# A change to a kernel

A Trainium2 kernel in raw Bass. Each change is traced through the code before it is run; then its result is given, and at the end why.

## The inputs

From the reference program:

~~~python
kernel_name = 'mk_seq_preln_d2_jaxref_r8_4417a1'
~~~

The reference program's inputs, by name, type and shape:

~~~text
L0_attn_x: float32 [2, 1024, 128]
L0_attn_ln1_g: float32 [2, 128]
L0_attn_ln1_b: float32 [2, 128]
L0_attn_ln2_g: float32 [2, 128]
L0_attn_ln2_b: float32 [2, 128]
L0_attn_wq: float32 [2, 128, 128]
L0_attn_bq: float32 [2, 128]
L0_attn_wk: float32 [2, 128, 128]
L0_attn_bk: float32 [2, 128]
L0_attn_wv: float32 [2, 128, 128]
L0_attn_bv: float32 [2, 128]
L0_attn_wo: float32 [2, 128, 128]
L0_attn_w1: float32 [2, 128, 512]
L0_attn_b1: float32 [2, 512]
L0_attn_w2: float32 [2, 512, 128]
L0_ffn_wqkv: float32 [2, 128, 1536]
L0_ffn_q_scale: float32 [2, 64]
L0_ffn_k_scale: float32 [2, 64]
L0_ffn_wo: float32 [2, 512, 128]
L0_ffn_ln_g: float32 [2, 128]
L0_ffn_ln_b: float32 [2, 128]
L0_ffn_w1: float32 [2, 128, 682]
L0_ffn_b1: float32 [2, 682]
L0_ffn_w2: float32 [2, 341, 128]
L0_ffn_b2: float32 [2, 128]
L1_attn_qkv_w: float32 [128, 384]
L1_attn_qkv_b: float32 [384]
L1_attn_rq_w: float32 [128, 32]
L1_attn_rq_b: float32 [32]
L1_attn_rkv_w: float32 [128, 64]
L1_attn_rkv_b: float32 [64]
L1_attn_rout_w: float32 [32, 128]
L1_attn_rout_b: float32 [128]
L1_attn_out_w: float32 [128, 128]
L1_attn_out_b: float32 [128]
L1_attn_gl_w: float32 [8, 1]
L1_attn_gr_w: float32 [8, 1]
L1_ffn_Wr: float32 [128, 64]
L1_ffn_br: float32 [64]
L1_ffn_Wup: float32 [64, 128, 32]
L1_ffn_bup: float32 [64, 32]
L1_ffn_Wgate: float32 [64, 128, 32]
L1_ffn_bgate: float32 [64, 32]
L1_ffn_Wdown: float32 [64, 32, 128]
L1_ffn_bdown: float32 [64, 128]
~~~

## The kernel

This version passes the check below. Parts that the changes do not touch are left out, as marked.

~~~python
from contextlib import ExitStack
import numpy as np
import concourse.bass as bass
from concourse import mybir
P = 128
T = 2048
SEQ = 1024
NB = T // SEQ
NT = T // P
TPS = SEQ // P
CH = 512
NCH = T // CH
# ... lines 13 to 33 left out
def build(nc, a, out):
    ctx = ExitStack()
    with ctx, nc.allow_non_contiguous_dma(reason="biases as columns, one element per partition"):
        def sb(name, shape, dt=F32, stack=ctx):
            return stack.enter_context(nc.sbuf_tensor(name, shape, dt))
        groups = {}
        def sems(phase, names, stack=ctx):
            if (phase, stack) not in groups:
                groups[phase, stack] = [stack.enter_context(nc.semaphore(f"{phase}_{n}")) for n in names.split()]
            return groups[phase, stack]
# ... lines 44 to 57 left out
        psb = ctx.enter_context(nc.psum_tensor("psb", [P, 8, CH], F32))
# ... lines 59 to 67 left out
        def cs(c):
            return slice(c * CH, (c + 1) * CH)
        loaded, turned, kept, made = sems("start", "loaded turned kept made")
        with ExitStack() as st:
            xtok = sb("xtok", [P, NT, P], stack=st)
            with nc.Block() as block:
                @block.sync
                def _(sp):
                    sp.dma_start(ident[:], a["c_ident"]).then_inc(loaded, 16)
                    sp.dma_start(xtok[:], a["L0_attn_x"].rearrange("b (n p) d -> p (b n) d", p=P)).then_inc(loaded, 16)
                @block.vector
                def _(dve):
                    dve.memset(ones_mean[:], 1.0 / P)
                    dve.memset(rowsel[:], 0.0).then_inc(made, 1)
                    dve.wait_ge(made, 1)
                    for c in range(NCH):
                        dve.memset(rowsel[32 * c:32 * c + 1, c, :], 1.0)
                    dve.memset(eps[:], EPS).then_inc(made, 1)
                    dve.wait_ge(loaded, 32)
                    dve.tensor_copy(identb[:], ident[:]).then_inc(made, 1)
                    for c in range(NCH):
                        dve.wait_ge(turned, c + 1)
                        dve.tensor_copy(X[:, cs(c)], bank[c]).then_inc(kept, 1)
                @block.tensor
                def _(pe):
                    pe.wait_ge(loaded, 32)
                    for c in range(NCH):
                        for j in range(4):
                            last = pe.transpose(psb[:, c, j * P:(j + 1) * P], xtok[:, 4 * c + j, :], ident[:])
                        last.then_inc(turned, 1)
            clear([loaded, turned, kept, made])
        def layer_norm(tag, src, dst, gain=None, bias=None, loads=None, shift=False, add=None):
            g = loaded, moved, mean_rdy, centred, squared, var_rdy, std_rdy, inv, spread, scaled, normed = sems(
                f"norm{'even' if int(tag[1:]) % 2 == 0 else 'odd'}",
                "loaded moved mean_rdy centred squared var_rdy std_rdy inv spread scaled normed")
            HALF = P // 2
            with ExitStack() as st:
# ... lines 105 to 111 left out
                with nc.Block() as block:
                    if loads is not None:
                        @block.sync
                        def _(sp):
                            total[0] = loads(sp, loaded)
                            sp.wait_ge(loaded, total[0])
                    @block.vector
                    def _(dve):
# ... lines 120 to 133 left out
                        for c in range(NCH):
                            dve.wait_ge(spread, c + 1)
                            if gain is None:
                                dve.tensor_tensor(dst[:, cs(c)], xc[:, cs(c)], bank[c], ALU.mult).then_inc(scaled, 1)
                            else:
                                dve.scalar_tensor_tensor(out=dst[:, cs(c)], in0=xc[:, cs(c)], scalar=gain, in1=bank[c],
                                                         op0=ALU.mult, op1=ALU.mult).then_inc(scaled, 1)
                    @block.scalar
                    def _(act):
                        if shift:
                            for c in range(NCH):
                                o = c * CH + (1 if c * CH % SEQ == 0 else 0)
                                act.activation(hs[HALF:P, o:(c + 1) * CH], src[HALF:P, o - 1:(c + 1) * CH - 1], ACT.Copy).then_inc(moved, 1)
                        for c in range(NCH):
                            act.wait_ge(centred, c + 1)
                            act.activation(sq[:, cs(c)], xc[:, cs(c)], ACT.Square).then_inc(squared, 1)
                        act.wait_ge(var_rdy, 1)
                        act.activation(rstd[:], psb[:, 4, 0:NT], ACT.Sqrt, bias=eps[:, 0:1]).then_inc(std_rdy, 1)
                        if gain is not None:
                            for c in range(NCH):
                                act.wait_ge(scaled, c + 1)
                                act.activation(dst[:, cs(c)], dst[:, cs(c)], ACT.Identity, bias=bias).then_inc(normed, 1)
# ... lines 156 to 175 left out
        def project_add(tag, weights, sources, dst):
            g = summed, added = sems("project", "summed added")
            with nc.Block() as block:
                @block.tensor
                def _(pe):
                    for c in range(NCH):
                        for j, w in enumerate(weights):
                            last = pe.matmul(bank[c], w, sources[j][:, cs(c)], start=(j == 0), stop=(j == len(weights) - 1))
                        last.then_inc(summed, 1)
                @block.vector
                def _(dve):
                    for c in range(NCH):
                        dve.wait_ge(summed, c + 1)
                        dve.tensor_tensor(dst[:, cs(c)], dst[:, cs(c)], bank[c], ALU.add).then_inc(added, 1)
            clear(g)
        def attention(tag, kind, units, heads, width, scale, Q, K, V, q_heads, mask, result, bias):
            g = (ready, copied, staged, scored, maxed, shifted, exped, turned, kept, mixed, summed, inverted, normed,
                 back, stored, valued, out_kept, out_turned) = sems(
                "attention", "ready copied staged scored maxed shifted exped turned kept mixed summed inverted normed back "
# ... lines 195 to 202 left out
            with ExitStack() as st:
                qz = sb(f"{tag}_qz", [P, units, per, P], F32 if kind == "band" else F32R, stack=st)
                qt = sb(f"{tag}_qt", [P, units, P], stack=st) if kind == "heads" else None
                pr = sb(f"{tag}_pr", [P, 2, 2 * CH], stack=st)
                sh = sb(f"{tag}_sh", [P, 2, sets, keys], stack=st) if kind != "full" else None
                pt = sb(f"{tag}_pt", [P, 2, 2 * CH], stack=st)
# ... lines 209 to 244 left out
                with nc.Block() as block:
                    @block.gpsimd
                    def _(pool):
                        if kind == "band":
                            pool.memset(qz[:], 0.0).then_inc(ready, 1)
# ... lines 250 to 261 left out
                        def tile(n, first):
                            if kind == "heads":
                                pool.wait_ge(copied, n + 1)
                            for k in range(units):
                                if not first:
                                    pool.wait_ge(scored, (n - 1) * units + k + 1)
                                if kind == "full":
                                    last = pool.tensor_copy(qz[:, k, 0, :], Q[:, k, ds(n * P, P)])
                                elif kind == "band":
                                    v = qz[:, k, :, :].rearrange("p (b o) n -> p b o n", o=2)
                                    pool.tensor_copy(v[0:64, :, 0, :], Q[0:64, 2 * k:2 * k + 2, ds(n * P, P)]).then_inc(staged, 1)
                                    last = pool.tensor_copy(v[64:128, :, 1, :], Q[64:128, 2 * k:2 * k + 2, ds(n * P, P)])
                                else:
                                    last = pool.tensor_tensor(
                                        qz[:, k, :, :], qt[:, k, :].unsqueeze(1).broadcast_to([P, per, P]),
                                        q_heads.unsqueeze(2).broadcast_to([P, per, P]), ALU.mult)
                                last.then_inc(staged, 1)
                                if kind == "heads":
                                    if not first:
                                        pool.wait_ge(mixed, (n - 1) * units + k + 1)
# ... lines 282 to 288 left out
                    def _(pe):
                        def scores(n, k, U, early):
                            b = k % 2
                            pe.wait_ge(staged, (U + 1) * per_stage)
                            if not early:
                                pe.wait_ge(exped if kind == "full" else shifted, U - 1)
                            if kind == "full":
                                for c in range(2):
                                    for i in range(2):
                                        last = pe.matmul(psb[:, 2 * b + c, :], qz[:, k, 0, :],
                                                         K[i][:, k, ds((n // TPS) * SEQ + c * CH, CH)], start=(i == 0), stop=(i == 1))
                            else:
                                for c in range(2):
# ... lines 302 to 304 left out
                                    for h in range(2):
                                        kk = K[:, 2 * k + c, ds(n * P + 64, keys)] if kind == "band" else K[:, k, ds(n * P, keys)]
                                        last = pe.matmul(psb[:, 2 * b + c, h * keys:(h + 1) * keys], qz[:, k, 2 * c + h, :], kk,
                                                         start=False, stop=True, skip_group_check=True)
                            last.then_inc(scored, 1)
                        def turn(n, k, U, first):
                            pe.wait_ge(exped, U + 1)
# ... lines 312 to 316 left out
                            last.then_inc(turned, 1)
                        def mix(n, k, U):
# ... lines 319 to 339 left out
                            last.then_inc(mixed, 1)
                        def turn_back(n):
                            pe.wait_ge(normed, n + 1)
# ... lines 343 to 350 left out
                        def behind(n, k, U, first):
# ... lines 352 to 355 left out
                            if k == 1 and not first:
                                pe.wait_ge(out_kept if kind == "heads" else normed, n)
# ... lines 358 to 373 left out
                    def _(dve):
                        def shift(n, k, U, early):
                            b = k % 2
                            dve.wait_ge(scored, U + 1)
                            if kind == "full":
                                dve.tensor_reduce(mx[:, b, :], sview(b), AX, ALU.max).then_inc(maxed, 1)
                                dve.wait_ge(maxed, U + 1)
                                if not early:
                                    dve.wait_ge(exped, U - 1)
# ... lines 383 to 385 left out
                            dve.tensor_reduce(m, sview(b), AX, ALU.max).then_inc(maxed, 1)
                            dve.wait_ge(maxed, U + 1)
                            if not early:
                                dve.wait_ge(exped, U - 1)
# ... lines 390 to 395 left out
                        def total(n, k, U, first):
                            if kind == "band":
                                if k == 0 and not first:
                                    dve.wait_ge(normed, n)
                                dve.wait_ge(exped, U + 1)
                                dve.tensor_reduce(su[:, k * per:(k + 1) * per], pview(k % 2), AX, ALU.add).then_inc(summed, 1)
                        def norm(n):
                            if kind == "heads":
# ... lines 404 to 407 left out
                                dve.reciprocal(su[:, :].rearrange("p (k h) -> p k h", h=per), sums).then_inc(inverted, 1)
                                dve.wait_ge(inverted, n + 1)
                                dve.tensor_tensor(osb[:, :].rearrange("p (k h w) -> p k h w", h=per, w=width), o,
                                                  su[:, :].rearrange("p (k h) -> p k h", h=per).unsqueeze(3).broadcast_to([P, units, per, width]),
                                                  ALU.mult).then_inc(normed, 1)
                                return
                            dve.wait_ge(mixed, (n + 1) * units)
# ... lines 415 to 417 left out
                            dve.reciprocal(su[:], o[:, :, width] if ones else su[:]).then_inc(inverted, 1)
                            dve.wait_ge(inverted, n + 1)
                            dve.tensor_tensor(osb[:, :].rearrange("p (h w) -> p h w", w=width), o[:, :, 0:width],
                                              su[:].unsqueeze(2).broadcast_to([P, heads, width]), ALU.mult).then_inc(normed, 1)
# ... lines 422 to 428 left out
                    def _(act):
                        def keep(n, k, U, first):
# ... lines 431 to 435 left out
                            act.wait_ge(turned, U + 1)
                            if not (first and k < 2):
                                act.wait_ge(mixed, U - 1)
                            act.activation(pt[:, k % 2, :], psb[:, 4:6, :].rearrange("p a n -> p (a n)"), ACT.Copy).then_inc(kept, 1)
                        def exp(n, k, U, early):
                            b = k % 2
                            act.wait_ge(shifted, U + 1)
                            if not early:
                                act.wait_ge(turned, U - 1)
                                if kind == "band":
                                    act.wait_ge(summed, U - 1)
                            if kind == "full":
                                act.activation(pview(b), sview(b), ACT.Exp, bias=nm[:, b, :], scale=scale).then_inc(exped, 1)
                            else:
                                act.activation(pview(b), sh[:, b, :, :], ACT.Exp, scale=scale).then_inc(exped, 1)
                        def keep_out(n):
                            act.wait_ge(mixed, (n + 1) * units)
# ... lines 453 to 456 left out
                                act.activation(result[:, :, ds(n * P, P)], bank[7].rearrange("p (j n) -> p j n", n=P), ACT.Copy).then_inc(stored, 1)
                            else:
                                act.activation(result[:, ds(n * P, P)], psb[:, 7, 0:P], ACT.Identity, bias=bias).then_inc(stored, 1)
                        def begin():
                            if kind == "band":
                                act.wait_ge(ready, 2)
                            elif kind == "heads":
                                act.wait_ge(ready, 1)
                        def fetch(n):
                            act.activation(qt[:], Q[:, :, ds(n * P, P)], ACT.Copy).then_inc(copied, 1)
                        def tile(n, first, last):
                            U = n * units
                            for k in range(units):
                                if kind == "heads" and k == 0 and not last:
                                    act.wait_ge(staged, (n + 1) * units)
                                    fetch(n + 1)
                                keep(n, k, U + k, first)
                                if k + 2 < units:
                                    exp(n, k + 2, U + k + 2, False)
                                elif not last:
                                    exp(n + 1, k + 2 - units, U + k + 2, False)
                                if kind != "heads" and k == 1 and not first:
                                    store(n - 1)
                        begin()
                        if kind == "heads":
                            fetch(0)
                        exp(0, 0, 0, True)
                        exp(0, 1, 1, True)
                        tile(0, True, False)
                        with act.Fori(1, NT - 1) as n:
                            tile(n, False, False)
                        tile(NT - 1, False, True)
                        if kind == "heads":
                            keep_out(NT - 1)
                        store(NT - 1)
                clear(g)
        def window_attention(tag, Q, K, V, VS, masks, prs, pt, scale):
            HW = SEQ // 2 // 64
            groups = [(b, half, j) for b in range(NB) for half in range(2) for j in range(4)]
# ... lines 496 to 504 stand in the diff
                nm = sb(f"{tag}_nm", [P, 2, HW], stack=st)
                su = sb(f"{tag}_su", [P, 2, HW], stack=st)
                rs = sb(f"{tag}_rs", [P, 2, HW], stack=st)
                def first_token(n):
                    b, half, j = groups[n]
                    return b * SEQ + half * CH
# ... lines 511 to 536 stand in the diff
                            b, half, j = groups[n]
                            t = first_token(n)
                            if n >= 2:
                                pe.wait_ge(exped, n - 1)
# ... lines 541 to 547 stand in the diff
                                                 K[:, j, o:o + P], start=False, stop=True, skip_group_check=True)
                            last.then_inc(scored, 1)
                        def turn(n):
                            pe.wait_ge(scaled, n + 1)
                            for a2, kept in enumerate((kept_a, kept_v)):
                                if n:
                                    pe.wait_ge(kept, n)
                                for w in range(4):
                                    last = pe.transpose(psb[:, 4 + a2, w * P:(w + 1) * P], prs[n % NP][:, 4 * a2 + w, :], ident[:])
                                last.then_inc(turned, 1)
                        def mix(n):
                            b, half, j = groups[n]
                            t = first_token(n)
                            pe.wait_ge(kept_a, n + 1)
                            pe.wait_ge(kept_v, n + 1)
                            if n >= 2:
                                pe.wait_ge(normed, n - 1)
                            for w in range(HW):
                                tile, odd = divmod(t // 64 + w, 2)
                                v = V if odd else VS
                                for h in range(2):
                                    last = pe.matmul(psb[64 * h:64 * h + 64, 6 + n % 2, w * 64:(w + 1) * 64], v[:, tile, 2 * j + h, :],
                                                     pt[:, n % 2, w, 64 * h:64 * h + 64], start=True, stop=True, skip_group_check=True)
                            last.then_inc(mixed, 1)
                        scores(0)
                        scores(1)
                        for n in range(NG):
                            if n + 2 < NG:
                                scores(n + 2)
                            if n:
                                mix(n - 1)
                            turn(n)
                        mix(NG - 1)
                    @block.vector
                    def _(dve):
                        def top(n):
                            dve.wait_ge(scored, n + 1)
                            dve.tensor_reduce(mx[:, n % 2, :], sview(n), AX, ALU.max).then_inc(maxed, 1)
                            dve.wait_ge(maxed, n + 1)
                            if n >= 2:
                                dve.wait_ge(exped, n - 1)
                            dve.tensor_scalar(nm[:, n % 2, :], mx[:, n % 2, :], -scale, None, ALU.mult).then_inc(negated, 1)
                        def invert(n):
                            dve.wait_ge(exped, n + 1)
                            if n >= 2:
                                dve.wait_ge(scaled, n - 1)
                            dve.reciprocal(rs[:, n % 2, :], su[:, n % 2, :]).then_inc(inverted, 1)
                        def keep(n):
                            dve.wait_ge(turned, 2 * n + 2)
                            if n >= 2:
                                dve.wait_ge(mixed, n - 1)
                            dve.tensor_copy(pt[:, n % 2, 4:8, :], bank[5].rearrange("p (w n) -> p w n", n=P)).then_inc(kept_v, 1)
                        def put(n):
                            j = groups[n][2]
                            t = first_token(n)
                            dve.wait_ge(mixed, n + 1)
                            dve.tensor_copy(Q[:, j, t:t + CH], bank[6 + n % 2]).then_inc(normed, 1)
                        top(0)
                        top(1)
                        for n in range(NG):
# ... lines 608 to 610 left out
                            if n + 2 < NG:
# ... lines 612 to 614 left out
                        keep(NG - 1)
                        put(NG - 1)
                    @block.scalar
                    def _(act):
                        def exp(n):
                            act.wait_ge(negated, n + 1)
                            if n >= NP:
                                act.wait_ge(turned, 2 * (n - NP) + 2)
                            if n >= 2:
                                act.wait_ge(inverted, n - 1)
# ... lines 625 to 627 left out
                            last.then_inc(exped, 1)
                        def keep(n):
                            act.wait_ge(turned, 2 * n + 1)
                            if n >= 2:
                                act.wait_ge(mixed, n - 1)
                            act.activation(pt[:, n % 2, 0:4, :], bank[4].rearrange("p (w n) -> p w n", n=P), ACT.Copy).then_inc(kept_a, 1)
                        exp(0)
                        for n in range(NG):
                            if n:
                                keep(n - 1)
                            if n + 1 < NG:
                                exp(n + 1)
                        keep(NG - 1)
# ... lines 641 to 644 left out
        with ExitStack() as st:
# ... lines 646 to 654 left out
            with nc.Fori(0, LAYERS) as l:
# ... lines 656 to 673 left out
                with ExitStack() as sa:
# ... lines 675 to 680 left out
                    g = q_rdy, k_rdy, q_out, k_out, q_upper, k_upper, q_rest, k_rest, v_rdy, v_out = sems(
                        "A1", "q_rdy k_rdy q_out k_out q_upper k_upper q_rest k_rest v_rdy v_out", st)
                    with ExitStack() as sc, nc.Block() as block:
                        qf = sb("A_qf", [P, 2, CH], stack=sc)
                        kf = sb("A_kf", [P, 2, CH], stack=sc)
                        @block.tensor
                        def _(pe):
                            for c in range(NCH):
                                for h in range(HEADS):
                                    n = 2 * c + h
                                    if c:
                                        pe.wait_ge(q_out, n - 1)
                                    pe.matmul(bank[h], wq[:, h, :, :].rearrange("p i d -> p (i d)"), XL[:, cs(c)], start=True, stop=True).then_inc(q_rdy, 1)
                                    if c:
                                        pe.wait_ge(k_out, n - 1)
                                    pe.matmul(bank[2 + h], wk[:, h, :, :].rearrange("p i d -> p (i d)"), XL[:, cs(c)], start=True, stop=True).then_inc(k_rdy, 1)
                                for j in range(4):
                                    last = pe.matmul(psb[:, 4 + c, j * P:(j + 1) * P], XL[:, (4 * c + j) * P:(4 * c + j + 1) * P],
                                                     wv[:], start=True, stop=True)
                                last.then_inc(v_rdy, 1)
                        @block.vector
                        def _(dve):
# ... lines 703 to 707 left out
                            for c in range(NCH):
                                o = (c * CH) % SEQ
                                for h in range(HEADS):
# ... lines 711 to 715 left out
                                    dve.scalar_tensor_tensor(out=qf[:, h, :], in0=bank[h], scalar=bq[:, h:h + 1],
                                                             in1=rot[:, o:o + CH], op0=ALU.add, op1=ALU.mult).then_inc(q_out, 1)
                                    dve.wait_ge(k_rdy, n + 1)
                                    dve.scalar_tensor_tensor(out=kf[:, h, :], in0=bank[2 + h], scalar=bk[:, h:h + 1],
                                                             in1=rot[:, o:o + CH], op0=ALU.add, op1=ALU.mult).then_inc(k_out, 1)
# ... lines 721 to 724 left out
                        def _(pool):
                            for n in range(2 * NCH):
                                c, h = divmod(n, 2)
                                pool.wait_ge(k_upper, n + 1)
                                pool.tensor_tensor(KL[:, h, cs(c)], kf[:, h, :], KH[:, h, cs(c)], ALU.subtract).then_inc(k_rest, 1)
                        @block.scalar
                        def _(act):
                            for c in range(NCH):
                                for h in range(HEADS):
                                    n = 2 * c + h
                                    act.wait_ge(q_out, n + 1)
                                    act.activation(QS[:, h, cs(c)], qf[:, h, :], ACT.Copy).then_inc(q_upper, 1)
                                    act.wait_ge(k_out, n + 1)
                                    act.activation(KH[:, h, cs(c)], kf[:, h, :], ACT.Copy).then_inc(k_upper, 1)
                                act.wait_ge(v_rdy, c + 1)
                                act.activation(V3[:, c * 8:(c + 1) * 8, 0:DH], bank[4 + c].rearrange("p (g w) -> p g w", w=DH),
                                               ACT.Copy).then_inc(v_out, 1)
# ... lines 742 to 745 left out
                g = hid_rdy, scaled, sig_rdy, hid_out, sum_rdy, added = sems("A4", "hid_rdy scaled sig_rdy hid_out sum_rdy added", st)
                with ExitStack() as sa, nc.Block() as block:
                    sg = sb("A_sg", [P, 2, CH], stack=sa)
                    hb = sb("A_hb", [P, 2, CH], stack=sa)
                    @block.tensor
                    def _(pe):
                        def down(u):
                            c, j = divmod(u, 4)
                            pe.wait_ge(hid_out, u + 1)
                            last = pe.matmul(bank[4 + c], w2[:, j, :], hb[:, u % 2, :], start=(j == 0), stop=(j == 3))
                            last.then_inc(sum_rdy, 1)
                        for u in range(4 * NCH):
                            c, j = divmod(u, 4)
                            if u >= 4:
                                pe.wait_ge(hid_out, u - 3)
                            pe.matmul(bank[u % 4], w1[:, j * P:(j + 1) * P], XL[:, cs(c)], start=True, stop=True).then_inc(hid_rdy, 1)
                            if u:
                                down(u - 1)
                        down(4 * NCH - 1)
                    @block.scalar
                    def _(act):
                        act.wait_ge(scaled, 1)
                        for u in range(4 * NCH):
                            act.wait_ge(hid_rdy, u + 1)
                            if u >= 2:
                                act.wait_ge(hid_out, u - 1)
                            act.activation(sg[:, u % 2, :], bank[u % 4], ACT.Sigmoid, bias=bhs[:, u % 4:u % 4 + 1],
                                           scale=1.702).then_inc(sig_rdy, 1)
                    @block.vector
                    def _(dve):
                        dve.tensor_scalar(bhs[:], bh[:], 1.702, None, ALU.mult).then_inc(scaled, 1)
                        def add(c):
                            dve.wait_ge(sum_rdy, 4 * c + 4)
                            dve.tensor_tensor(H[:, cs(c)], H[:, cs(c)], bank[4 + c], ALU.add).then_inc(added, 1)
                        for u in range(4 * NCH):
                            dve.wait_ge(sig_rdy, u + 1)
                            if u >= 2:
                                dve.wait_ge(sum_rdy, u - 1)
                            dve.scalar_tensor_tensor(out=hb[:, u % 2, :], in0=bank[u % 4], scalar=bh[:, u % 4:u % 4 + 1],
                                                     in1=sg[:, u % 2, :], op0=ALU.add, op1=ALU.mult).then_inc(hid_out, 1)
                            if u >= 5 and u % 4 == 1:
                                add(u // 4 - 1)
                        add(NCH - 1)
# ... lines 789 to 791 left out
        with ExitStack() as st:
# ... lines 793 to 801 left out
            mask = sb("F_mask", [P, 2, CH], BF16, stack=st)
# ... lines 803 to 809 left out
            def ffn_weights(l):
# ... lines 811 to 815 left out
                for i in range(2):
                    for j, (o, m) in enumerate(FFN_BLOCKS):
# ... lines 818 to 827 left out
            with nc.Fori(0, LAYERS) as l:
                with ExitStack() as sa:
# ... lines 830 to 833 left out
                    g = (loaded, moved, zeroed, staged, made, squared, v_kept, summed, rooted, inv, roped, unit, turned, q_kept, k_kept,
                         dstep, scaled, v_moved) = sems("F1", "loaded moved zeroed staged made squared v_kept summed rooted inv roped unit "
                                                        "turned q_kept k_kept dstep scaled v_moved", st)
                    with ExitStack() as sc, nc.Block() as block:
# ... lines 838 to 846 left out
                        def _(sp, l=l):
                            issue(sp, loaded, ffn_weights(l))
                            for n in range(NT):
                                sp.wait_ge(v_kept, n + 1)
                                if n + 1 < NT:
                                    sp.dma_start(VS[0:HALF, n + 1, :, :], V[HALF:P, n, :, :]).then_inc(v_moved, 16)
                                sp.dma_start(VS[HALF:P, n, :, :], V[0:HALF, n, :, :]).then_inc(v_moved, 16)
                            sp.wait_ge(loaded, 16 * FFN_LOADS)
                            sp.wait_ge(v_moved, 16 * (2 * NT - 1))
                        @block.gpsimd
                        def _(pool):
                            pool.memset(KT[:, :, 0:P], 0.0)
                            pool.memset(VS[0:HALF, 0, :, :], 0.0).then_inc(zeroed, 1)
# ... lines 860 to 872 left out
                        def _(pe):
                            def make(n, o, first):
                                pe.wait_ge(staged, n + 1)
# ... lines 876 to 883 left out
                            def turn(n, o, first):
# ... lines 885 to 890 left out
                                last.then_inc(turned, 1)
# ... lines 892 to 903 left out
                        def _(dve):
# ... lines 905 to 914 left out
                            last.then_inc(scaled, 1)
                            dve.wait_ge(scaled, 1)
                            def rope(n, o, first):
                                dve.wait_ge(squared, n + 1)
                                if not first:
                                    dve.wait_ge(turned, n - 1)
# ... lines 921 to 940 left out
                        def _(act):
# ... lines 942 to 944 left out
                            def stage(n, o):
                                act.activation(hst[:, o, :], hs[:, ds(n * P, P)], ACT.Copy).then_inc(staged, 1)
                            def tile(n, o, first, last):
# ... lines 948 to 952 left out
                                if not last:
                                    stage(n + 2, o)
                                act.wait_ge(summed, n + 1)
                                act.activation(rn[:, o, :], rn[:, o, :], ACT.Sqrt).then_inc(rooted, 1)
                            def keep(n):
                                act.wait_ge(turned, n + 1)
# ... lines 959 to 961 left out
                            stage(0, 0)
                            stage(1, 1)
                            act.wait_ge(zeroed, 1)
# ... lines 965 to 979 left out
                    window_attention("F2", QT, KT, V, VS, mask, [u.rearrange("p (w n) -> p w n", n=P) for u in (XL[:, 0:2 * CH], XL[:, 2 * CH:T])]
# ... lines 981 to 985 left out
                g = a_rdy, g_rdy, gelu_rdy, hid_out, sum_rdy, added = sems("F4", "a_rdy g_rdy gelu_rdy hid_out sum_rdy added", st)
                with ExitStack() as sa, nc.Block() as block:
                    gl = sb("F_gl", [P, 2, CH], stack=sa)
                    hb = sb("F_hb", [P, 2, CH], stack=sa)
# ... lines 990 to 1009 left out
                    def _(act):
                        for u in range(NU):
                            j = u % NJ
                            m = FFN_BLOCKS[j][1]
                            act.wait_ge(g_rdy, u + 1)
                            if u >= 2:
                                act.wait_ge(hid_out, u - 1)
                            act.activation(gl[0:m, u % 2, :], psb[0:m, 2 * (u % 2), :], ACT.Gelu, bias=bag[0:m, 3 + j:4 + j]).then_inc(gelu_rdy, 1)
# ... lines 1018 to 1039 left out
        with ExitStack() as st:
# ... lines 1041 to 1073 left out
            with ExitStack() as sa:
# ... lines 1075 to 1078 left out
                mask = sb("G_mask", [P, 2 * CH], BF16, stack=sa)
                g = loaded, picked, qk_rdy, qk_out, upper, rest, q_rdy, k_rdy, q_kept, k_kept, v_rdy, v_out, rq_rdy, rq_out, zeroed = sems(
                    "G1", "loaded picked qk_rdy qk_out upper rest q_rdy k_rdy q_kept k_kept v_rdy v_out rq_rdy rq_out zeroed", st)
                with ExitStack() as sc, nc.Block() as block:
                    mraw = sb("G_mraw", [P, 2 * CH], stack=sc)
                    repr_ = sb("G_repr", [P, 4, NU * P], F32R, stack=sc)
                    qk = sb("G_qk", [P, 2, 2, CH], stack=sc)
                    hi = sb("G_hi", [P, 2, 2, CH], F32R, stack=sc)
                    lo = sb("G_lo", [P, 2, 2, CH], F32R, stack=sc)
                    @block.sync
                    def _(sp):
                        sp.dma_start(mraw[:], a["c_local"]).then_inc(loaded, 16)
                    @block.tensor
                    def _(pe):
# ... lines 1093 to 1107 left out
                        def repeat(c):
                            pe.wait_ge(upper, 2 * c + 2)
                            pe.wait_ge(rest, 2 * c + 2)
                            for u in range(NU):
                                n = NU * c + u
                                for i, (kept, rdy) in enumerate(((q_kept, q_rdy), (k_kept, k_rdy))):
# ... lines 1114 to 1125 left out
                    def _(dve):
# ... lines 1127 to 1130 left out
                        def keep(c):
                            for u in range(NU):
                                n = NU * c + u
                                dve.wait_ge(k_rdy, n + 1)
                                dve.tensor_copy(KX[:, u, P + c * CH:P + (c + 1) * CH], bank[6 + n % 2]).then_inc(k_kept, 1)
# ... lines 1136 to 1149 left out
                    def _(pool):
                        pool.memset(V[:, 0:P], 0.0).then_inc(zeroed, 1)
                        for c in range(NCH):
                            for i in range(2):
                                pool.wait_ge(upper, 2 * c + i + 1)
                                if c >= 2:
                                    pool.wait_ge(q_rdy, NU * (c - 1))
                                    pool.wait_ge(k_rdy, NU * (c - 1))
                                pool.tensor_tensor(lo[:, c % 2, i, :], qk[:, c % 2, i, :], hi[:, c % 2, i, :], ALU.subtract).then_inc(rest, 1)
                    @block.scalar
                    def _(act):
# ... lines 1161 to 1166 left out
                        for c in range(NCH):
# ... lines 1168 to 1175 left out
                            act.activation(V[:, P + c * CH:P + (c + 1) * CH], bank[3], ACT.Copy).then_inc(v_out, 1)
# ... lines 1177 to 1181 left out
            g = (loaded, dstep, pooled, proj, keyed, valued, scored, shifted, exped, turned, kept, mixed, normed, back) = sems(
                "G3", "loaded dstep pooled proj keyed valued scored shifted exped turned kept mixed normed back", st)
            with ExitStack() as sa, nc.Block() as block:
# ... lines 1185 to 1198 left out
                def _(sp):
                    sp.dma_start(mraw[:], a["c_latent"]).then_inc(loaded, 16)
                @block.vector
                def _(dve):
# ... lines 1203 to 1218 left out
                    for b in range(NB):
                        dve.wait_ge(scored, b + 1)
# ... lines 1221 to 1223 left out
                        dve.wait_ge(exped, b + 1)
                        step(dve.tensor_reduce(sm[:], pr[:, :, :, :].rearrange("p t h n -> p (t h) n"), AX, ALU.add))
                        step(dve.reciprocal(sm[:], sm[:]))
                        for i in range(4):
                            dve.wait_ge(turned, 4 * b + i + 1)
                            dve.tensor_copy(pt[:, 4 * i:4 * i + 4, :], bank[4 + i % 2].rearrange("p (j n) -> p j n", n=P)).then_inc(kept, 1)
                        dve.wait_ge(mixed, b + 1)
                        dve.tensor_tensor(on[:, :, :].rearrange("p t (h d) -> p (t h) d", d=DH),
                                          psb[:, 6, 0:TPS * LD].rearrange("p (g d) -> p g d", d=DH),
                                          sm[:].unsqueeze(2).broadcast_to([P, TPS * LH, DH]), ALU.mult).then_inc(normed, 1)
# ... lines 1234 to 1240 left out
                def _(pe):
# ... lines 1242 to 1249 left out
                    for b in range(NB):
# ... lines 1251 to 1257 left out
                        last.then_inc(scored, 1)
                        pe.wait_ge(exped, b + 1)
                        pe.wait_ge(valued, 2)
                        for i in range(4):
# ... lines 1262 to 1269 left out
                            last.then_inc(turned, 1)
# ... lines 1271 to 1273 left out
                        last.then_inc(mixed, 1)
                        pe.wait_ge(normed, b + 1)
# ... lines 1276 to 1279 left out
                def _(act):
                    for b in range(NB):
                        act.wait_ge(shifted, b + 1)
                        if b:
                            act.wait_ge(turned, 4 * b)
                            act.wait_ge(normed, b)
                        act.activation(pr[:, :, :, :].rearrange("p t h n -> p (t h n)"), sh[:, :, :, :].rearrange("p t h n -> p (t h n)"),
                                       ACT.Exp, scale=DH ** -0.5).then_inc(exped, 1)
            clear(g)
            g = rem_rdy, rem, gate_rdy, gate, diff, prod, mixd, out_rdy, added = sems("G4", "rem_rdy rem gate_rdy gate diff prod mixd out_rdy added", st)
# ... lines 1290 to 1294 left out
                def _(pe):
                    for c in range(NCH):
                        pe.matmul(bank[c], wrout[:], LO[:, cs(c)], start=True, stop=True).then_inc(rem_rdy, 1)
                    for c in range(NCH):
                        pe.wait_ge(rem, c + 1)
                        pe.matmul(bank[4 + c], GL[:], LT[:, cs(c)], start=True, stop=False)
                        pe.matmul(bank[4 + c], GR[:], R[:, cs(c)], start=False, stop=True).then_inc(gate_rdy, 1)
                    for c in range(NCH):
                        pe.wait_ge(mixd, c + 1)
                        pe.matmul(bank[c], wout[:], D[:, cs(c)], start=True, stop=True).then_inc(out_rdy, 1)
# ... lines 1305 to 1324 left out
                def _(act):
                    for c in range(NCH):
                        act.wait_ge(gate_rdy, c + 1)
                        act.activation(gt[:, cs(c)], bank[4 + c], ACT.Sigmoid).then_inc(gate, 1)
# ... lines 1329 to 1332 left out
        with ExitStack() as st:
# ... lines 1334 to 1361 left out
            g = (loaded, load0, load1, up_rdy, gate_rdy, silu, biased, gated, logit, rstep, exped, scored, turned, halved, kept,
                 compared, summed, turned_g, rowed, written, spread, less, tied, counted, chosen, denom, inverted, spread_d, upper,
                 weighted) = sems(
# ... lines 1365 to 1389 left out
            with ExitStack() as sa, nc.Block() as block:
# ... lines 1391 to 1407 left out
                def _(sp):
                    issue(sp, loaded, [(bd[:], a["L1_ffn_bdown"])] + down_weights(0, 0) + down_weights(1, 1))
                    def fetch(i):
                        for o in range(2):
                            sp.wait_ge(biased, (2 * i + o - 1) * NCH)
                            issue(sp, load[o], up_weights(2 * i + o, o))
                    with sp.Fori(1, PAIRS - 1) as i:
                        fetch(i)
                    sp.wait_ge(rowed, 1)
                    sp.dma_start(scratch.rearrange("(q e) -> q e", e=E), GT[:]).then_inc(written, 16)
                    sp.wait_ge(written, 16)
                    sp.dma_start(Gb[:], scratch.rearrange("(o n) -> o n", o=1).broadcast_to([P, T])).then_inc(spread, 16)
                    fetch(PAIRS - 1)
                    sp.wait_ge(loaded, 16 * 5)
                @block.tensor
                def _(pe):
# ... lines 1424 to 1441 left out
                    pe.wait_ge(scored, 1)
                    for t in range(NT):
                        last = pe.transpose(psb[0:E, 2 + t // 4, (t % 4) * P:(t % 4 + 1) * P], lg[:, t, :], ident[:])
                    last.then_inc(turned, 1)
# ... lines 1446 to 1469 left out
                    pe.wait_ge(inverted, 1)
                    for c in range(NCH):
                        pe.matmul(psb[0:E, c, :], rowsel[:, c, 0:E], FAB[:, 0, 0:CH], start=True, stop=True).then_inc(spread_d, 1)
                @block.scalar
                def _(act):
                    def unit(i, o, c, first):
                        u = (2 * i + o) * NCH + c
                        act.wait_ge(up_rdy, u + 1)
                        act.activation(hall[:, ds((2 * i + o) * T + c * CH, CH)], bank[6], ACT.Silu, bias=bu[:, o:o + 1]).then_inc(silu, 1)
# ... lines 1479 to 1487 left out
                    act.activation(lg, lg, ACT.Exp).then_inc(exped, 1)
# ... lines 1489 to 1497 left out
                def _(pool):
                    def pair(i):
                        for o in range(2):
                            for c in range(NCH):
                                u = (2 * i + o) * NCH + c
                                u8 = o * NCH + c
                                h = hall[:, ds((2 * i + o) * T + c * CH, CH)]
                                pool.wait_ge(biased, u + 1)
                                pool.wait_ge(silu, u + 1)
                                pool.tensor_tensor(tick[:, u8:u8 + 1], eps[:], eps[:], ALU.mult)
                                pool.tensor_tensor(h, h, tt[:, c % 2, :], ALU.mult).then_inc(gated, 1)
                    with pool.Fori(0, PAIRS) as i:
                        pair(i)
                @block.vector
                def _(dve):
# ... lines 1513 to 1520 left out
                    dve.wait_ge(exped, 1)
                    step(dve.tensor_reduce(m1[:], lg, AX, ALU.add))
                    step(dve.reciprocal(m1[:], m1[:]))
                    dve.tensor_tensor(lg, lg, m1[:].unsqueeze(2).broadcast_to([P, NT, E]), ALU.mult).then_inc(scored, 1)
                    dve.wait_ge(turned, 1)
# ... lines 1526 to 1598 left out
                    dve.reciprocal(FAB[:, 0, 0:CH], FAB[:, 0, 0:CH]).then_inc(inverted, 1)
# ... lines 1600 to 1609 left out
            g = (load0, load1, picked, fs_rdy, hid, down_n, added) = sems("M3", "load0 load1 picked fs_rdy hid down_n added", st)
# ... lines 1611 to 1615 left out
                def _(sp):
                    with sp.Fori(1, PAIRS) as i:
                        for o in range(2):
                            sp.wait_ge(down_n, (2 * i + o - 1) * NCH)
                            issue(sp, load[o], down_weights(2 * i + o, o))
# ... lines 1621 to 1647 left out
                def _(act):
                    def pair(i, first):
                        for o in range(2):
                            if not first:
                                act.wait_ge(load[o], i * NL * 16)
                                act.wait_ge(fs_rdy, (2 * i + o - 1) * NCH)
                            act.activation(selr[:, o, :], sel[:, o, :], ACT.Copy).then_inc(picked, 1)
                    pair(0, True)
                    with act.Fori(1, PAIRS) as i:
                        pair(i, False)
# ... lines 1658 to 1675 left out
        g = turned, kept, stored = sems("end", "turned kept stored")
        with ExitStack() as st, nc.Block() as block:
            xtok = sb("ytok", [P, NT, P], stack=st)
            @block.tensor
            def _(pe):
                for c in range(NCH):
                    for j in range(4):
                        n = 4 * c + j
                        last = pe.transpose(psb[:, c, j * P:(j + 1) * P], X[:, n * P:(n + 1) * P], ident[:])
                    last.then_inc(turned, 1)
            @block.vector
            def _(dve):
                for c in range(NCH):
                    dve.wait_ge(turned, c + 1)
                    dve.tensor_copy(xtok[:, 4 * c:4 * c + 4, :], bank[c].rearrange("p (j n) -> p j n", n=P)).then_inc(kept, 1)
            @block.sync
            def _(sp):
                o = out.rearrange("b (n p) d -> p (b n) d", p=P)
                for c in range(NCH):
                    sp.wait_ge(kept, c + 1)
                    sp.dma_start(o[:, 4 * c:4 * c + 4, :], xtok[:, 4 * c:4 * c + 4, :]).then_inc(stored, 16)
                sp.wait_ge(stored, 16 * NCH)
def constants():
# ... lines 1699 to 1707 left out
    half = np.arange(0, 64, 2).astype(f)
# ... lines 1709 to 1769 left out
~~~

## The check

Each version is built for the chip and then run in the instruction-level simulator with its race detector on. The run must end, and the outputs must be finite and agree with the reference within bounds. A version can fail by a data race, a semaphore race, a deadlock, NaN or inf, wrong values, a read of memory that it has not written, or a refusal by the build. The simulator fills memory that was never written with NaN and refuses most reads of bytes that still belong to an earlier tile.

## Change 1, to the kernel above

~~~diff
--- before.py
+++ after.py
@@ -496,9 +496,8 @@
             NG = len(groups)
             NQ = 3
             NP = len(prs)
-            g = (zeroed, staged0, staged1, staged2, scored, maxed, negated, exped, inverted, scaled, turned, kept_a, kept_v, mixed, normed) = sems(
-                "windows", "zeroed staged0 staged1 staged2 scored maxed negated exped inverted scaled turned kept_a kept_v mixed normed")
-            staged = (staged0, staged1, staged2)
+            g = (zeroed, staged, scored, maxed, negated, exped, inverted, scaled, turned, kept_a, kept_v, mixed, normed) = sems(
+                "windows", "zeroed staged scored maxed negated exped inverted scaled turned kept_a kept_v mixed normed")
             with ExitStack() as st:
                 qz = sb(f"{tag}_qz", [P, NQ, HW, 2, 64], stack=st)
                 mx = sb(f"{tag}_mx", [P, 2, HW], stack=st)
@@ -511,26 +510,31 @@
                 def sview(n):
                     return psb[:, 2 * (n % 2):2 * (n % 2) + 2, :].rearrange("p a (w n) -> p (a w) n", n=P)
                 with nc.Block() as block:
-                    @block.sync
-                    def _(sp):
-                        sp.wait_ge(zeroed, 1)
-                        for n, (b, half, j) in enumerate(groups):
+                    @block.gpsimd
+                    def _(pool):
+                        def stage(n):
+                            j = groups[n][2]
                             t = first_token(n)
                             if n >= NQ:
-                                sp.wait_ge(scored, n - NQ + 1)
+                                pool.wait_ge(scored, n - NQ + 1)
                             for h in range(2):
                                 r = slice(64 * h, 64 * h + 64)
-                                sp.dma_start(qz[r, n % NQ, :, h, :], Q[r, j, t:t + CH].rearrange("p (w q) -> p w q", q=64)).then_inc(staged[n % NQ], 16)
-                        for o in range(NQ):
-                            sp.wait_ge(staged[o], 32 * len(range(o, NG, NQ)))
-                    @block.gpsimd
-                    def _(pool):
+                                if n or h:
+                                    pool.wait_ge(staged, 2 * n + h)
+                                pool.tensor_copy(qz[r, n % NQ, :, h, :], Q[r, j, t:t + CH].rearrange("p (w q) -> p w q", q=64)).then_inc(staged, 1)
                         pool.memset(qz[:], 0.0).then_inc(zeroed, 1)
+                        pool.wait_ge(zeroed, 1)
+                        for n in range(NQ):
+                            stage(n)
                         for n in range(NG):
                             p = prs[n % NP]
                             pool.wait_ge(inverted, n + 1)
                             pool.wait_ge(exped, n + 1)
+                            pool.wait_ge(staged, 2 * min(n + NQ, NG))
                             pool.tensor_tensor(p, p, rs[:, n % 2, :].unsqueeze(2).broadcast_to([P, HW, P]), ALU.mult).then_inc(scaled, 1)
+                            if n + NQ < NG:
+                                pool.wait_ge(scaled, n + 1)
+                                stage(n + NQ)
                     @block.tensor
                     def _(pe):
                         def scores(n):
@@ -541,7 +545,7 @@
                             for a2 in range(2):
                                 bk = 2 * (n % 2) + a2
                                 pe.matmul(bank[bk], identb[:], masks[:, 0 if half == 0 and a2 == 0 else 1, :], start=True, stop=False, skip_group_check=True)
-                            pe.wait_ge(staged[n % NQ], 32 * (n // NQ + 1))
+                            pe.wait_ge(staged, 2 * n + 2)
                             for w in range(HW):
                                 o = P + t + (w - 1) * 64
                                 last = pe.matmul(psb[:, 2 * (n % 2) + w // 4, w % 4 * P:(w % 4 + 1) * P], qz[:, n % NQ, w, :, :].rearrange("p h q -> p (h q)"),
~~~

### Trace

1. The diff, hunk by hunk.
 - Hunk 1: the semaphores `staged0, staged1, staged2` and the tuple `staged` become one semaphore `staged`. The list drops from 15 names to 13.
 - Hunk 2: the `@block.sync` staging by DMA is removed, with its `zeroed` wait and its closing waits. A `stage(n)` on gpsimd copies Q into `qz[r, n % NQ, :, h, :]`. Added waits on gpsimd are on `zeroed`, `staged`, `scored` and `scaled`. The multiply of `p` stays.
 - Hunk 3: `scores(n)` on PE waits for `staged` at `2 * n + 2` in place of `32 * (n // NQ + 1)`.

2. Shapes and legality. HW = 1024 // 2 // 64 = 8 and `qz` is `[P, 3, 8, 2, 64]`, F32 by default. The destination `qz[r, n % NQ, :, h, :]` is [64, 8, 64] with a step of 128 elements between the eight rows. The source `Q[r, j, t:t + CH]` is 512 elements viewed as (8, 64). The counts match. Both sides use the same partitions, 0–63 or 64–127. Both are in SBUF: Q was a DMA source before the change, and the Trainium skill's PSUM page says that DMA cannot reach PSUM. So GpSimd reads no PSUM. The old DMA came from the sync queue, which does no cast, so Q's values are 4-byte values of the same kind as qz. No rounding to a narrower type appears.

3. Group count and indices. `groups` has 2 · 2 · 4 = 16 entries, so NG = 16. `stage` takes `j = groups[n][2]` and `t = first_token(n)`, both defined for 0..15. The largest t is 1024 + 512 = 1536, and t + CH = 2048 stays within T.

4. Increments of `staged`. Each `stage(n)` gives two, one per h. Prologue: stage(0) gives 1 and 2, stage(1) gives 3 and 4, stage(2) gives 5 and 6. Before each copy except the first, `pool.wait_ge(staged, 2 * n + h)` requires every earlier increment: stage(1), h = 0 waits for 2; stage(2), h = 1 waits for 5. Could the value 2n + 2 be met by other increments than those of stage(n)? The copies are chained one at a time, so value 2n + 2 always means that all copies through group n have finished. One semaphore therefore replaces the three without ambiguity, and these are compute increments of 1, not sixteen DMA engine increments.

5. PE's count. scores(0) waits for 2, scores(1) for 4, scores(2) for 6, scores(3) for 8, scores(15) for 32. The final total is 16 · 2 = 32. Old value for n = 3 was 32 · 2 on slot 0, which was the second pair of DMAs; the new 8 is the same event.

6. Memset against copy and matmul. `pool.memset(qz[:], 0.0)` increments `zeroed`, and `pool.wait_ge(zeroed, 1)` precedes stage(0). The off-diagonal zeros that PE reads are ordered too: memset, then zeroed, then copies, then `staged`, then PE. The skill's GPSIMD page warns that successive Pool instructions are no barrier between Q7 cores; here waits stand between them, and the memset-to-copy dependency stays on the same partitions besides.

7. Reuse of a qz slot. stage(3) writes slot 0 that scores(0) read. It waits `scored` ≥ 3 − 3 + 1 = 1. The `scored` increment is on the last matmul of scores(0), and the skill's TensorE page has matmuls completing in program order. stage(15) writes slot 0, read by scores(12), and waits for 13. In both cases the reader is finished. Two writers of one slot, stage(n) and stage(n + 3), are on one engine and chained through `staged`.

8. Q as both source and result. `put(n)` on DVE writes `Q[:, j, t:t + CH]`. Can put(n) overtake stage(n), now that Pool reads Q? put(n) waits `mixed` ≥ n + 1. mix(n) follows the kept copies, which wait `turned`, which follows `scaled` n + 1; the multiply follows `exped` n + 1, which rests on `scored` n + 1, and PE had waited `staged` 2n + 2. So the read has ended. put(n) and stage(m) with m ≠ n touch different (j, t) pairs: j from 0..3 and t from 0, 512, 1024, 1536 are distinct regions. No overlap.

9. The multiply in the loop. First trip, n = 0: `inverted` 1, `exped` 1, then `staged` ≥ 2 · min(3, 16) = 6, which the prologue supplies. The multiply raises `scaled` to 1; `pool.wait_ge(scaled, 1)` passes; stage(3) brings `staged` to 8. Trip n = 1 waits 2 · 4 = 8. Middle trip n = 7 waits 2 · 10 = 20; stages 0..9 have been issued, giving 20. Trip n = 12 waits 30, and then stage(15) reaches 32. Trips 13, 14 and 15 wait 2 · 16 = 32 and stage nothing. No wait asks for more than has been issued earlier on Pool.

10. Does Pool block PE in a cycle? Previously sync could stage independently of the multiplies; now stage(n + 3) comes after multiply n. PE starts scores(0), scores(1), scores(2) from the prologue. scores(2) also waits `exped` 1. Then turn(0) waits `scaled` 1, which needs invert(0) and exp(0), both resting on scores(0). Next, scores(3) waits `exped` 2 and `staged` 8, so multiply 0 only. In general scores(n + 2) in PE's trip n needs stage(n + 2), which Pool issues after multiply n − 1. Multiply n − 1 needs exp(n − 1) and invert(n − 1).
 - exp(n − 1) waits `negated` n (scores(n − 1) and earlier), `inverted` n − 2, and `turned` for group n − 1 − NP. Those transposes are in earlier PE trips for any NP ≥ 1.
 - invert(n − 1) waits `exped` n and `scaled` n − 2, that is multiply n − 3.
 All lie earlier than scores(n + 2).

11. DVE's own order is partly left out (lines 608–614). top(n + 2) there waits `scored` n + 3, hence multiply n − 1, hence invert(n − 1). Were invert(n − 1) placed in the DVE's trip n − 1, it would precede top(n + 2) of trip n. Could an unseen order defer invert past that? Exp on ACT needs `inverted` n − 1 for exp(n), so invert cannot lag far, and the printed tail holds only `keep(NG - 1)` and `put(NG - 1)`, so invert(15) belongs to the loop at n = 15 or sooner. With one invert per trip that places invert(n) in trip n, ahead of need. The printed lines show no cycle.

12. The scored wait in stage(n + 3): needs `scored` ≥ n + 1. Pool has already waited `exped` n + 1, which implies it. It adds no blocking.

13. Buffer of the multiply. `p = prs[n % NP]` and `rs[:, n % 2, :]` have unchanged producers and readers: invert(n) waits `scaled` n − 1 before overwriting `rs`, and exp(n) waits `turned` before overwriting `prs`. Copies touch qz and Q only, disjoint from these.

14. Removed sync block. Its closing waits drained DMAs before the block end. The replacement copies are drained by Pool itself (`staged` 32 at trip 13) and by PE's scores(15). The unpacked tuple has 13 names on both sides: zeroed, staged, scored, maxed, negated, exped, inverted, scaled, turned, kept_a, kept_v, mixed, normed. Order agrees. The clear is in lines left out; `g` holds all 13, so each layer starts from 0 if it clears `g`.

15. Forecast. Nothing found stands as a fault. The riskiest new access is Pool's overwrite of a qz slot while PE might still read it, closed by `pool.wait_ge(scored, n - NQ + 1)`; the tie of staging to the multiply is covered by the prologue of three stages. The remaining doubt is the DVE order in the lines left out. The version is expected to pass.

Verdict before the run: it passes the check (chance of passing: 92 in 100).

### Result

The version passed the check. It also gave the right result on a Trainium2 chip.

## Why change 1 passed

A near version failed with a data race:

~~~text
RaceCondition: Serialization hazard (Pool instruction with Q7 core 0 reading SBUF partitions 64-79 then Pool instruction with Q7 core 4 reading SBUF partitions 64-79): the earlier instruction is Pool instruction #129 and engine Pool is only synchronized with Pool instructions through #127 when the current instruction issues; two Q7 cores both reading, or both writing, the same 16 SBUF partitions at the same time can corrupt data and hang the Pool engine (seen on trn2 hardware). Make the Pool engine wait for the earlier instruction's completion before it issues the current one.
Earlier instruction:
[cut]
~~~

From that version to this one:

~~~diff
--- before.py
+++ after.py
@@ -520,4 +520,6 @@
                             for h in range(2):
                                 r = slice(64 * h, 64 * h + 64)
+                                if n or h:
+                                    pool.wait_ge(staged, 2 * n + h)
                                 pool.tensor_copy(qz[r, n % NQ, :, h, :], Q[r, j, t:t + CH].rearrange("p (w q) -> p w q", q=64)).then_inc(staged, 1)
                         pool.memset(qz[:], 0.0).then_inc(zeroed, 1)
@@ -529,6 +531,8 @@
                             pool.wait_ge(inverted, n + 1)
                             pool.wait_ge(exped, n + 1)
+                            pool.wait_ge(staged, 2 * min(n + NQ, NG))
                             pool.tensor_tensor(p, p, rs[:, n % 2, :].unsqueeze(2).broadcast_to([P, HW, P]), ALU.mult).then_inc(scaled, 1)
                             if n + NQ < NG:
+                                pool.wait_ge(scaled, n + 1)
                                 stage(n + NQ)
                     @block.tensor
~~~

The place where this most easily breaks is Pool against itself. The message counts Q7 cores from the operand's start partition. The copy with h = 1, on `slice(64 * h, 64 * h + 64)`, starts at partition 64, so core 0 handles partitions 64–79. The multiply `pool.tensor_tensor(p, p, ...)` and the memset start at 0, so there core 4 handles those partitions. The rule comes from the message: two cores must not both read, or both write, the same 16 partitions at once, so Pool must wait for the earlier instruction. That the tensors differ is no protection.

The near version lacked `pool.wait_ge(staged, 2 * min(n + NQ, NG))` before the multiply. It also lacked the `staged` wait inside `stage` and the `scaled` wait after the multiply, but neither of those orders an h = 1 copy before the multiply that follows it. Its message names core 0 reading 64–79 and then core 4 reading 64–79, the order of an h = 1 copy followed by a multiply; likely stage(2) with h = 1 and then multiply 0.

In the passing version that wait asks for 6 at n = 0, which means all three prologue stages are complete. The reverse order, multiply and then copy, is held by `pool.wait_ge(scaled, n + 1)`, and memset and then copy by `pool.wait_ge(zeroed, 1)`. Neither of these was removed alone in any run (not run).

The trace in hindsight. The forecast was right, but its reasons missed the main risk. Steps 6 and 9 came nearest: step 6 saw that waits stand between Pool instructions, and step 9 showed that the wait before the multiply can be met (6, 20, 30, 32).
Step 6, false: "the memset-to-copy dependency stays on the same partitions besides". As a second closure this fails: on partitions 64–79 the memset uses core 4 and the h = 1 copy uses core 0, so the same partitions do not close it; the `zeroed` wait does.
Step 15, false: "The riskiest new access is Pool's overwrite of a qz slot". The near version failed at Pool copy against Pool multiply.
Step 13's disjoint buffers do not close that risk.
Step 11 rested on left-out lines; the pass settles that doubt about deadlock.

To carry over. When work moved to Pool mixes operands that start at partition 0 and at partition 64, count the Q7 cores from each start partition, and require a completion wait in both directions between instructions whose different cores both read, or both write, the same 16 partitions, even when the tensors are disjoint.
